# Fast-weight memory, expert feed-forward, convolution and gated recurrence

A Trainium2 kernel in raw Bass, and a series of changes to it. Each change is traced through the code, then its result is given.

The kernel is written per engine, and counting semaphores order the queues. In the first loop, T = 16 steps update four memory weight slots: the Pool engine scales slots of `Ps` into `Q` and `R` and subtracts `R` from `Q`, the tensor engine puts new gradients into PSUM banks, and the Vector engine adds `Q` and the gradients in `new_weights`. An eight-expert feed-forward follows, then 3×3 convolutions on padded images, and then a recurrence of S = 256 steps. The recurrence works in chunks of 16 steps: `inputs_part` fills one pair of PSUM banks for the next chunk while `recurrent` adds to the other pair, and the scalar and Vector engines pass gates and state back through `h_new`. The sync engine loads the inputs and stores `xs` once `x_done` is raised.

## The inputs

The reference program's inputs, by name, type and shape:

~~~text
x: float32 [4, 16, 16, 64]
L0_conv_Wq: float32 [64, 64]
L0_conv_Wk: float32 [64, 64]
L0_conv_Wv: float32 [64, 64]
L0_conv_w_lr: float32 [64]
L0_conv_w_forget: float32 [64]
L0_conv_w_eta: float32 [64]
L0_conv_w1_0: float32 [64, 128]
L0_conv_w2_0: float32 [128, 64]
L0_conv_w1_1: float32 [64, 128]
L0_conv_w2_1: float32 [128, 64]
L0_ffn_Wr: float32 [64, 8]
L0_ffn_br: float32 [8]
L0_ffn_ln_g: float32 [8, 64]
L0_ffn_ln_b: float32 [8, 64]
L0_ffn_W1: float32 [8, 64, 256]
L0_ffn_b1: float32 [8, 256]
L0_ffn_W2: float32 [8, 256, 64]
L0_ffn_b2: float32 [8, 64]
L1_conv_w1: float32 [1, 1, 64, 16]
L1_conv_b1: float32 [1, 1, 1, 16]
L1_conv_w2: float32 [3, 3, 64, 16]
L1_conv_b2: float32 [1, 1, 1, 16]
L1_conv_w3: float32 [1, 1, 64, 1]
L1_conv_b3: float32 [1, 1, 1, 1]
L1_ffn_U_i: float32 [64, 64]
L1_ffn_V_i: float32 [64, 64]
L1_ffn_b_i: float32 [64]
L1_ffn_U_f: float32 [64, 64]
L1_ffn_V_f: float32 [64, 64]
L1_ffn_b_f: float32 [64]
L1_ffn_U_c: float32 [64, 64]
L1_ffn_V_c: float32 [64, 64]
L1_ffn_b_c: float32 [64]
L1_ffn_U_o: float32 [64, 64]
L1_ffn_V_o: float32 [64, 64]
L1_ffn_b_o: float32 [64]
~~~

## The kernel

This version passes the check below. Parts that the changes do not touch are left out, as marked.

~~~python
from contextlib import ExitStack
import concourse.bass as bass
from concourse import mybir
import numpy as np
F32 = mybir.dt.float32
ALU = mybir.AluOpType
ACT = mybir.ActivationFunctionType
AX = mybir.AxisListType.X
B, T, C, D = 4, 16, 16, 64
DE = 128
NTOK = B * T * C
NT = NTOK // 128
E, H, HC = 8, 256, 2
W = 16
S = W * W
PADW = W + 2
KAPPA = 0.044715
RT2PI = float(np.sqrt(2.0 / np.pi))
CH = 16
TB = B * C
FILL, FILL_N = 3, 512
LEAD = 6
AFTER = (8, 14, 10, 4, 0, 20, 4, 28)
L2B, L2A, L1B, L1A = range(4)
GAPS = (0, 0, 0, 0, 0, 0, 0)
SQ = float(np.sqrt(3.0 * RT2PI * KAPPA))
def wide(ap, n):
    return bass.AP(ap.tensor, ap.offset, [*ap.ap, [0, n]])
def mid(ap, n):
    return bass.AP(ap.tensor, ap.offset, [ap.ap[0], [0, n], *ap.ap[1:]])
def build(nc, i_, out):
    with ExitStack() as ctx:
        def sb(name, shape):
            return ctx.enter_context(nc.sbuf_tensor(name, shape, F32))
        names = {}
        def sem(name):
            if name not in names:
                names[name] = ctx.enter_context(nc.semaphore(name))
            return names[name]
        bk = ctx.enter_context(nc.psum_tensor("bk", [128, 8, 512], F32))
# ... lines 41 to 64 left out
        b3 = sb("b3", [128, 1])
        lu = sb("lu", [D + 1, 3, D])
        lv = sb("lv", [D, 3, D])
        notfirst = sb("notfirst", [128, NT * E])
        xs = sb("xs", [128, NT, D])
# ... lines 70 to 93 left out
        KK = sb("KK", [128, NT, 2 * D])
        QV = sb("QV", [128, NT, 2 * D])
# ... lines 96 to 102 left out
        def part(base, n, k):
            return mem[:, base:base + n * k].rearrange("p (n k) -> p n k", n=n)
        WB = B * 2 * DE
        Ps = [part(0, 4, 256), part(WB, 4, 256)]
        Q = part(2 * WB, 4, 256)
        R = part(3 * WB, 4, 256)
# ... lines 109 to 121 left out
        FS = sb("FS", [128, 4, 128])
# ... lines 123 to 127 left out
        XT = KK
        x2A = sb("x2A", [128, NTOK])
        t1T = sb("t1T", [128, NTOK])
        L = sb("L", [128, NT, E])
# ... lines 132 to 153 left out
        xcT = x2A[0:D + 1]
        img = [sb(f"img{n}", [128, PADW, PADW]) for n in range(2)]
        zim = [sb(f"zim{n}", [128, PADW, PADW]) for n in range(2)]
        rz = [sb(f"rz{n}", [128, S]) for n in range(2)]
        sc0 = sb("sc0", [128, NT, D + 1])
        b3n = sb("b3n", [128, 1])
        A3 = part(3 * WB - NT * D, NT, D)
        scanned = part(3 * WB, NT, D + 1)
        prod = part(4 * WB, NT, D + 1)
        t3T = part(0, S, B)[0:D + 1]
        hist = part(S * B, S + 1, B)[0:D + 1]
        lvh = sb("lvh", [D + 1, 3, D])
        gp = sb("gp", [D, B, 3])
        og = sb("og", [D, B])
        cs = bk[0:D, 4, 0:6 * B].rearrange("p (n b k) -> p n b k", n=2, b=B)
        warm = sb("warm", [1, 2])
        idle = ctx.enter_context(nc.sbuf_tensor("idle", [128, 128 + FILL_N], mybir.dt.bfloat16))
        def inner(t):
            return t[:, 1:1 + W, 1:1 + W]
        block = ctx.enter_context(nc.Block())
        @block.sync
        def _(sp):
            sp.dma_start(xm[:, :, :], i_["xm"]).then_inc(sem("ld_x"), 16)
            for dst, key, s in ((consts[:, :], "consts", "ld_id"), (wqk[:, :], "wqk", "ld_a"), (wv[:, :], "wv", "ld_a"),
                                (wgate[:, :], "wgate", "ld_a"),
# ... lines 179 to 184 left out
                                (w3[:, :], "w3", "ld_3"), (b3[:, :], "b3", "ld_3"), (cb2[:, :], "cb2", "ld_3"),
                                (lu[:, :, :], "lu", "ld_l"), (lv[:, :, :], "lv", "ld_l"),
                                (cw[:, :, :, :], "cw", "ld_cw")):
                sp.dma_start(dst, i_[key]).then_inc(sem(s), 16)
            sp.wait_ge(sem("x_done"), 1)
            sp.dma_start(out, xs[:, :, :]).then_inc(sem("stored"), 16)
            sp.wait_ge(sem("stored"), 16)
        @block.gpsimd
        def _(pool):
            nc.gpsimd.memset(idle[:, :], 0.0)
            nc.gpsimd.memset(xnT[:, :], 0.0).then_inc(sem("idle"), 1)
            nc.gpsimd.memset(pads[:, :, :], 0.0)
            nc.gpsimd.memset(sc0[:, :, :], 0.0)
            nc.gpsimd.memset(gp[:, :, :], 0.0)
            for t in (*img, *zim):
                nc.gpsimd.memset(t[:, :, :], 0.0)
            nc.gpsimd.memset(warm[:, :], 0.0).then_inc(sem("cleared"), 1)
            def k_rows(n):
                nc.gpsimd.tensor_tensor(ktokP[:, n, :, :], mid(KK[:, n, 0:D], B), wide(mb, D), ALU.mult).then_inc(sem("ktok"), 1)
            by_row = "p w (a c) -> p w a c"
            pool.wait_ge(sem("cleared"), 1)
            pool.wait_ge(sem("ld_id"), 16)
            pool.wait_ge(sem("KK"), 1)
            k_rows(0)
            pool.wait_ge(sem("ld_m"), 16)
            pool.wait_ge(sem("rates"), 1)
            nc.gpsimd.tensor_tensor(Q[:, 2:4, :].rearrange(by_row, a=2), Ps[0][:, 2:4, :].rearrange(by_row, a=2),
                                    mid(wide(alpha1[:, 0, :], 128), 2), ALU.mult).then_inc(sem("Q1"), 1)
            nc.gpsimd.tensor_tensor(Q[:, 0:2, :].rearrange(by_row, a=B), Ps[0][:, 0:2, :].rearrange(by_row, a=B),
                                    mid(wide(alpha2[:, 0:B], D), 2), ALU.mult).then_inc(sem("Q2"), 1)
            for n in range(1, NT):
                k_rows(n)
            for t in range(1, T):
                old, new = Ps[(t - 1) % 2], Ps[t % 2]
                pool.wait_ge(sem("Q2"), t)
                nc.gpsimd.tensor_tensor(R[:, 0:2, :].rearrange(by_row, a=B), old[:, 0:2, :].rearrange(by_row, a=B),
                                        mid(wide(beta2[:, t * B:(t + 1) * B], D), 2), ALU.mult).then_inc(sem("R2"), 1)
                pool.wait_ge(sem("p20"), t)
                pool.wait_ge(sem("p21"), t)
                nc.gpsimd.tensor_tensor(Q[:, 0:2, :].rearrange(by_row, a=B), new[:, 0:2, :].rearrange(by_row, a=B),
                                        mid(wide(alpha2[:, t * B:(t + 1) * B], D), 2), ALU.mult).then_inc(sem("S2"), 1)
                pool.wait_ge(sem("S2"), t)
                pool.wait_ge(sem("R2"), t)
                nc.gpsimd.tensor_tensor(Q[:, 0:2, :], Q[:, 0:2, :], R[:, 0:2, :], ALU.subtract).then_inc(sem("Q2"), 1)
                pool.wait_ge(sem("p10"), t)
                pool.wait_ge(sem("p11"), t)
                nc.gpsimd.tensor_tensor(Q[:, 2:4, :].rearrange(by_row, a=2), new[:, 2:4, :].rearrange(by_row, a=2),
                                        mid(wide(alpha1[:, t, :], 128), 2), ALU.mult).then_inc(sem("S1"), 1)
                pool.wait_ge(sem("S1"), t)
                pool.wait_ge(sem("R1"), t)
                nc.gpsimd.tensor_tensor(Q[:, 2:4, :], Q[:, 2:4, :], R[:, 2:4, :], ALU.subtract).then_inc(sem("Q1"), 1)
            nc.gpsimd.memset(w1g[:, :, :], 0.0)
            nc.gpsimd.memset(x2A[:, :], 0.0).then_inc(sem("zeros"), 1)
            pool.wait_ge(sem("zeros"), 1)
            pool.wait_ge(sem("ld_w1"), 48)
            nc.gpsimd.tensor_tensor(w1g[0:D, :, :], w1[0:D, :, :], wide(lng[:, :], H), ALU.mult).then_inc(sem("w1g"), 1)
            pool.wait_ge(sem("f_y"), 2)
            pool.wait_ge(sem("w1g"), 1)
            nc.gpsimd.memset(W3, 0.0).then_inc(sem("zeros3"), 1)
            nc.gpsimd.memset(hist[:, :, :], 0.0).then_inc(sem("h_zeros"), 1)
        @block.tensor
        def _(pe):
            def busy(count, bank, n=512):
                for _ in range(count):
                    nc.tensor.matmul(bk[:, bank, 0:n], idle[:, 0:128], idle[:, 128:128 + n], start=True, stop=True)
# ... lines 250 to 284 left out
            def grad_w11(t):
                pe.wait_ge(sem("h1tok"), t + 1)
                pe.wait_ge(sem("datok"), t + 1)
                for p in range(2):
                    ins = nc.tensor.matmul(bk[:, 5, p * 128:(p + 1) * 128], h1tokP[t % 2][:, p, :], datok[:, :], start=True, stop=True)
                ins.then_inc(sem("dw11"), 1)
            def grad_w10(t):
                pe.wait_ge(sem("ktok"), t // 2 + 1)
                for p in range(2):
                    ins = nc.tensor.matmul(bk[:, 6, p * 128:(p + 1) * 128],
                                           ktokP[:, t // 2, 2 * p:2 * p + 2, :].rearrange("p j d -> p (j d)"), da0tok[t % 2],
                                           start=True, stop=True)
                ins.then_inc(sem("dw10"), 1)
            pe.wait_ge(sem("kblk"), 2)
            pe.wait_ge(sem("ld_m"), 16)
            for t in range(T):
# ... lines 301 to 327 left out
                else:
                    for k in range(1, T):
# ... lines 330 to 332 left out
                        if k % 8 == 7:
                            ins.then_inc(sem("gram_ps"), 1)
                pe.wait_ge(sem("h1T"), t + 1)
                if t:
                    pe.wait_ge(sem("p11"), t)
# ... lines 338 to 448 left out
            def up_proj(g):
                for c in range(HC):
                    k = g * HC + c
                    if k >= 4:
                        pe.wait_ge(sem("hT"), k - 3)
                    nc.tensor.matmul(bk[:, 4 + k % 4, :], w1g[:, g % E, c * 128:(c + 1) * 128],
                                     x2A[:, g // E * 512:(g // E + 1) * 512], start=True, stop=True).then_inc(sem("hid_ps"), 1)
            def spread(g):
                if g >= 2:
                    pe.wait_ge(sem("hw"), g - 1)
                nc.tensor.matmul(bk[:, g % 2, :], sel[:, g % E * 128:(g % E + 1) * 128], W3[:, g // E * 512:(g // E + 1) * 512],
                                 start=True, stop=True).then_inc(sem("spread"), 1)
            def down_proj(g):
                hf, e = g // E, g % E
                if e == 0:
                    nc.tensor.matmul(bk[0:D, 2 + hf, :], b2[:, :], W8T[:, hf * 512:(hf + 1) * 512], start=True, stop=False,
                                     skip_group_check=True)
                pe.wait_ge(sem("hw"), g + 1)
                for c in range(HC):
                    ins = nc.tensor.matmul(bk[c * D:(c + 1) * D, 2 + hf, :], w2[:, e, c, :], hT[:, e, c, :],
                                           start=(e == 0 and c == 1), stop=(e == E - 1), skip_group_check=True)
                ins.then_inc(sem("down"), 1)
            def back(hf):
                pe.wait_ge(sem("yT"), hf + 1)
                for j in range(4):
                    ins = nc.tensor.matmul(bk[:, 2 + hf, j * D:(j + 1) * D], yT[hf][:, j * 128:(j + 1) * 128], fold[:, :],
                                           start=True, stop=True)
                ins.then_inc(sem("back"), 1)
# ... lines 477 to 506 left out
            for g in range(2):
# ... lines 508 to 510 left out
                ins.then_inc(sem("c1out"), 1)
            def taps(bank, kind, src, first, last):
                for k in range(9):
                    ins = nc.tensor.matmul(bk[:, bank, 0:S], cw[:, kind, k, :], src[:, k // 3:k // 3 + W, k % 3:k % 3 + W],
                                           start=(first and k == 0), stop=(last and k == 8), skip_group_check=True)
                return ins
            busy(AFTER[6], 0)
# ... lines 518 to 541 left out
            gate_at = ((0, 0), (0, D), (1, 0))
            def inputs_part(chunk, g):
                k, row = gate_at[g]
                nc.tensor.matmul(bk[row:row + D, 2 * (chunk % 2) + k, 0:CH * B], lu[:, g, :], t3T[:, chunk * CH:(chunk + 1) * CH, :],
                                 start=True, stop=False, skip_group_check=True)
            def recurrent(s, g):
                k, row = gate_at[g]
                c = s % CH * B
                return nc.tensor.matmul(bk[row:row + D, 2 * (s // CH % 2) + k, c:c + B], lvh[:, g, :], hist[:, s, :],
                                        start=False, stop=True, skip_group_check=True)
            for g in range(3):
                inputs_part(0, g)
            pe.wait_ge(sem("h_zeros"), 1)
            for s in range(S):
                pe.wait_ge(sem("h_new"), s + 1)
                recurrent(s, 0)
                recurrent(s, 1).then_inc(sem("gates_ig"), 1)
                recurrent(s, 2).then_inc(sem("gate_o"), 1)
                fills = FILL
                if 2 <= s % CH < 5 and s // CH + 1 < S // CH:
                    inputs_part(s // CH + 1, s % CH - 2)
                    fills = max(fills - 1, 0)
                for _ in range(fills if s + 1 < S else 0):
                    nc.tensor.matmul(bk[0:D, 5, 0:FILL_N], idle[:, 0:D], idle[:, 128:128 + FILL_N], start=True, stop=True)
            pe.wait_ge(sem("h_new"), S + 1)
            for n in range(NT):
                b, c = n // 2, n % 2
                ins = nc.tensor.transpose(bk[:, 7, n * D:(n + 1) * D], hist[0:D, 1 + c * 128:1 + (c + 1) * 128, b], ident[0:D, 0:D])
            ins.then_inc(sem("hs_ps"), 1)
        @block.scalar
        def _(act):
            def table(f):
                nc.scalar.activation(warm[:, 0:1], warm[:, 1:2], f)
            def root(n):
                act.wait_ge(sem("var"), n)
                nc.scalar.activation(sd[:, :], rs[:, :], ACT.Sqrt).then_inc(sem("std"), 1)
# ... lines 578 to 589 left out
            for n in range(2):
                act.wait_ge(sem("glog"), n + 1)
                nc.scalar.activation(gS[:, n * 512:(n + 1) * 512], bk[0:3, 2 + n, :], ACT.Tanh, scale=0.5).then_inc(sem("gS"), 1)
            for n in range(2):
                act.wait_ge(sem("v_ps"), n + 1)
# ... lines 595 to 599 left out
            for t in range(T):
# ... lines 601 to 604 left out
                nc.scalar.activation(gT[par][:, own], bk[:, 0, 0:TB], ACT.Gelu_apprx_tanh).then_inc(sem("g0"), 1)
                nc.scalar.activation(q0[:, :], bk[:, 0, 0:TB], ACT.Square, scale=SQ).then_inc(sem("q0"), 1)
                act.wait_ge(sem("a1"), t + 1)
                nc.scalar.activation(gT[par][:, other], bk[:, 2, 0:TB], ACT.Gelu_apprx_tanh).then_inc(sem("g1"), 1)
                nc.scalar.activation(q1[:, :], bk[:, 2, 0:TB], ACT.Square, scale=SQ).then_inc(sem("q1"), 1)
                act.wait_ge(sem("w21T_ps"), t + 1)
                nc.scalar.mul(W21T[:, :, :].rearrange("p a c -> p (a c)"), bk[:, 4, 0:256], -0.5).then_inc(sem("w21T"), 1)
                act.wait_ge(sem("u1"), t + 1)
                nc.scalar.activation(t1[:, :], u1[:, :], ACT.Tanh, scale=1.0 / 3.0).then_inc(sem("t1"), 1)
                act.wait_ge(sem("u0"), t + 1)
                nc.scalar.activation(t0[:, :], u0[:, :], ACT.Tanh, scale=1.0 / 3.0).then_inc(sem("t0"), 1)
                act.wait_ge(sem("gtok_ps"), t + 1)
                nc.scalar.copy(W11T[:, :, :].rearrange("p a c -> p (a c)"), bk[:, 3, 0:256]).then_inc(sem("w11T"), 1)
                if t == 0:
                    act.wait_ge(sem("lr"), 1)
                nc.scalar.activation(gtok[:, :], bk[:, 3, 256:384], ACT.Copy, scale=lr).then_inc(sem("gtok"), 1)
                act.wait_ge(sem("hdtok_ps"), t + 1)
                nc.scalar.copy(dtokP[par][other, :, :].rearrange("p a c -> p (a c)"), bk[other, 5, 0:256]).then_inc(sem("dtok"), 1)
                act.wait_ge(sem("w20T_ps"), t + 1)
                nc.scalar.mul(W20T[:, :, :].rearrange("p a c -> p (a c)"), bk[:, 6, 256:512], 0.5).then_inc(sem("w20T"), 1)
                act.wait_ge(sem("datok_ps"), t + 1)
                nc.scalar.activation(datok[:, :], bk[:, 0, 128:256], ACT.Copy, scale=own1[:, t:t + 1]).then_inc(sem("datok"), 1)
                nc.scalar.activation(h1tokP[par][own, :, :].rearrange("p a c -> p (a c)"), bk[own, 5, 0:256], ACT.Copy,
                                     scale=lrtok[own, t:t + 1]).then_inc(sem("h1tok"), 1)
                if t + 1 < T:
                    if t:
# ... lines 631 to 637 left out
            for n in range(2):
                act.wait_ge(sem("f_a0"), n + 1)
                nc.scalar.activation(g0F[:, n * 512:(n + 1) * 512], bk[:, 2 + n, :], ACT.Gelu_apprx_tanh, scale=1.0 / B).then_inc(sem("f_g0"), 1)
            for n in range(2):
                act.wait_ge(sem("f_a1"), n + 1)
                nc.scalar.activation(g1F[:, n * 512:(n + 1) * 512], bk[:, 6 + n, :], ACT.Gelu_apprx_tanh, scale=1.0 / B).then_inc(sem("f_g1"), 1)
            table(ACT.Sqrt)
            for k, dst in enumerate((c1a, c1b, c1a)):
# ... lines 646 to 657 left out
            def gelus(g):
                if g >= E:
                    act.wait_ge(sem("down"), g - E + 1)
                for c in range(HC):
                    act.wait_ge(sem("hid_ps"), g * HC + c + 1)
                    nc.scalar.activation(hT[:, g % E, c, :], bk[:, 4 + (g * HC + c) % 4, :], ACT.Gelu).then_inc(sem("hT"), 1)
            act.wait_ge(sem("md"), 1)
            nc.scalar.activation(p1[:, :], md[:, :], ACT.Tanh, scale=0.5).then_inc(sem("p12"), 1)
            for g in range(3):
                gelus(g)
# ... lines 668 to 680 left out
            act.wait_ge(sem("ld_3"), 48)
            act.wait_ge(sem("z"), 2)
            nc.scalar.activation(rz[0][:, :], bk[:, 0, 0:S], ACT.Relu, bias=cb2[:, 0:1]).then_inc(sem("rz"), 1)
            act.wait_ge(sem("z_ps"), 4)
            nc.scalar.activation(rz[1][:, :], bk[:, 1, 0:S], ACT.Relu, bias=cb2[:, 0:1]).then_inc(sem("rz"), 1)
            root(5)
            table(ACT.Tanh)
            act.wait_ge(sem("rec_init"), 1)
            for s in range(S):
                cols = slice(s % CH * B, (s % CH + 1) * B)
                bank = 2 * (s // CH % 2)
                act.wait_ge(sem("gates_ig"), s + 1)
                nc.scalar.activation(gp[:, :, 0:2], wide(bk[0:D, bank, cols], 2), ACT.Tanh)
                nc.scalar.activation(bk[0:D, 6, 1:3 * B:3], bk[D:2 * D, bank, cols], ACT.Tanh, scale=0.5).then_inc(sem("in_gate"), 1)
                act.wait_ge(sem("gate_o"), s + 1)
                nc.scalar.activation(og[:, :], bk[0:D, bank + 1, cols], ACT.Tanh, scale=0.5)
                act.wait_ge(sem("c_new"), s + 1)
                nc.scalar.activation(bk[0:D, 6, 16:16 + B], cs[:, s % 2, :, 2], ACT.Tanh, scale=0.5).then_inc(sem("tanh_c"), 1)
        @block.vector
        def _(dve):
            links, norms = [0], [0]
            def link(ins):
                links[0] += 1
                ins.then_inc(sem("dve"), 1)
                dve.wait_ge(sem("dve"), links[0])
            def own_step(ins):
                links[0] += 1
                ins.then_inc(sem("dve"), 1)
                return links[0]
            def newton(y, v, tmp):
                link(nc.vector.tensor_tensor(tmp, y, y, ALU.mult))
                link(nc.vector.scalar_tensor_tensor(tmp, tmp, -0.5, v, ALU.mult, ALU.mult))
                link(nc.vector.scalar_tensor_tensor(y, tmp, 1.5, y, ALU.add, ALU.mult))
            def rstd():
                norms[0] += 1
                dve.wait_ge(sem("std"), norms[0])
                link(nc.vector.reciprocal(sd[:, :], sd[:, :]))
                newton(sd[:, :], rs[:, :], nt[:, 0:NT])
            def norm(src, dst, eps, signal):
# ... lines 720 to 724 left out
                link(ins)
                nc.vector.tensor_scalar(rs[:, :], mv[:, :, 1], eps, None, ALU.add).then_inc(sem("var"), 1)
                nc.vector.tensor_tensor(xc[:, :, :], src, wide(mv[:, :, 0], D), ALU.subtract)
                rstd()
                ins = nc.vector.tensor_tensor(dst, xc[:, :, :], wide(sd[:, :], D), ALU.mult)
                if signal:
                    ins.then_inc(sem(signal), 1)
# ... lines 732 to 735 left out
            link(nc.vector.tensor_reduce(qkr[:, :, :], qksq[:, :, :].rearrange("p n (a c) -> p n a c", a=2), AX, ALU.add))
            nc.vector.tensor_scalar(qkv2[:, :, :], qkr[:, :, :], 1e-24, None, ALU.max).then_inc(sem("qk_sq"), 1)
            dve.wait_ge(sem("qk_n"), 1)
            link(nc.vector.reciprocal(qkr[:, :, :], qkr[:, :, :]))
            newton(qkr[:, :, :], qkv2[:, :, :], nt[:, :].rearrange("p (n a) -> p n a", a=2))
            qk = bk[:, 4:6, :].rearrange("p k (n c) -> p k n c", n=4)
            def unit(dst, a):
                return nc.vector.tensor_tensor(dst.rearrange("p (k n) c -> p k n c", n=4), qk[:, :, :, a * D:(a + 1) * D],
                                               wide(qkr[:, :, a].rearrange("p (k n) -> p k n", n=4), D), ALU.mult)
            unit(KK[:, :, 0:D], 1)
            unit(KK[:, :, D:2 * D], 1).then_inc(sem("KK"), 1)
# ... lines 747 to 764 left out
            for j in range(2):
                r = slice(64 * j, 64 * j + 64)
                nc.vector.tensor_copy(alpha1[r, :, :], alpha2[r, :].rearrange("p (t a j) -> p t a j", a=2, j=2)[:, :, :, j])
                ins = nc.vector.tensor_copy(beta1[r, 1:, :], beta2[r, B:].rearrange("p (t a j) -> p t a j", a=2, j=2)[:, :, :, j])
            ins.then_inc(sem("rates"), 1)
            link(nc.vector.tensor_reduce(lrtok[:, :], lrsel[:, :, :], AX, ALU.add))
            link(nc.vector.tensor_copy(own1[:, :], lrtok[:, :]))
            for j in range(2):
                ins = nc.vector.memset(own1[64 * j:64 * j + 64, j::2], 1.0)
            ins.then_inc(sem("lr"), 1)
            def masked(dst, src):
                return nc.vector.tensor_tensor(dst, src.rearrange("p (a c) -> p a c", a=2), mj, ALU.mult)
            from_bank, lo = (4, 6, 5, 6), (256, 0, 0, 0)
            def new_weights(t, w, signal):
                return nc.vector.tensor_tensor(Ps[t % 2][:, w, :], Q[:, w, :], bk[:, from_bank[w], lo[w]:lo[w] + 256],
                                               ALU.add).then_inc(sem(signal), 1)
            for t in range(T):
                par = t % 2
                own, other = slice(par * TB, (par + 1) * TB), slice((1 - par) * TB, (2 - par) * TB)
                def paired(tile, half):
                    return bass.AP(tile.tensor, tile.offset + half * TB, [tile.ap[0], [128 + 32, 2], [1, 32]])
                if t:
                    dve.wait_ge(sem("Q2"), t)
                    dve.wait_ge(sem("dw21"), t)
                    new_weights(t, L2B, "p21")
                    dve.wait_ge(sem("dw20"), t)
                    new_weights(t, L2A, "p20")
                    dve.wait_ge(sem("Q1"), t)
                    dve.wait_ge(sem("dw11"), t)
                    new_weights(t, L1B, "p11")
                dve.wait_ge(sem("h1_ps"), t + 1)
                masked(paired(hdP[par], par), bk[:, 1, 0:TB]).then_inc(sem("h1T"), 1)
                if t:
                    dve.wait_ge(sem("dw10"), t)
                    new_weights(t, L1A, "p10")
                else:
                    dve.wait_ge(sem("vneg"), 2)
                dve.wait_ge(sem("h1T"), t + 1)
                nc.vector.tensor_tensor(bk[:, 1, 0:TB], vneg[:, t * TB:(t + 1) * TB], bk[:, 1, 0:TB], ALU.add).then_inc(sem("v_sub"), 1)
                if t == 0:
                    for n in range(2):
                        first = 1 - n
                        dve.wait_ge(sem("gram_ps"), n + 1)
                        nc.vector.tensor_tensor(gram[:, 8 * n + first:8 * n + 8, :],
                                                bk[:, 6 - n, first * TB:].rearrange("p (t c) -> p t c", c=TB), mid(mg, 8 - first),
                                                ALU.mult).then_inc(sem("gram"), 1)
                dve.wait_ge(sem("q0"), t + 1)
                nc.vector.scalar_tensor_tensor(u0[:, :], q0[:, :], 3.0 * RT2PI, bk[:, 0, 0:TB], ALU.add, ALU.mult).then_inc(sem("u0"), 1)
                dve.wait_ge(sem("q1"), t + 1)
                nc.vector.scalar_tensor_tensor(u1[:, :], q1[:, :], 3.0 * RT2PI, bk[:, 2, 0:TB], ALU.add, ALU.mult).then_inc(sem("u1"), 1)
# ... lines 815 to 843 left out
            dve.wait_ge(sem("dw20"), T)
            new_weights(T, L2A, "p20")
            dve.wait_ge(sem("dw21"), T)
            new_weights(T, L2B, "p21")
            dve.wait_ge(sem("Q1"), T)
            dve.wait_ge(sem("dw11"), T)
# ... lines 850 to 853 left out
            PT = Ps[T % 2]
            link(nc.vector.tensor_tensor(FS[:, :, :], PT[:, :, 0:128], PT[:, :, 128:256], ALU.add))
            nc.vector.tensor_tensor(FW20[:, :, :], mid(FS[:, L2A, 0:D], 2), mid(FS[:, L2A, D:2 * D], 2), ALU.add)
            link(nc.vector.tensor_tensor(FW21[:, :], FS[:, L2B, 0:D], FS[:, L2B, D:2 * D], ALU.add))
            nc.vector.tensor_scalar(FW21[:, :], FW21[:, :], 1.0 / B, None, ALU.mult).then_inc(sem("FW"), 1)
            dve.wait_ge(sem("zeros"), 1)
            nc.vector.memset(x2A[D:D + 1, :], 1.0).then_inc(sem("x2A"), 1)
# ... lines 861 to 867 left out
            for n in range(2):
# ... lines 869 to 871 left out
                link(ins)
            link(norm(xs[:, :, :], XT[:, :, D:2 * D], 1e-5, None))
            link(nc.vector.tensor_tensor(st[:, :], sd[:, :], sd[:, :], ALU.mult))
            link(nc.vector.tensor_tensor(rs[:, :], mv[:, :, 1], st[:, :], ALU.mult))
            nc.vector.tensor_scalar(rs[:, :], rs[:, :], 1e-5, None, ALU.add).then_inc(sem("var"), 1)
            rstd()
            nc.vector.tensor_tensor(XT[:, :, 0:D], XT[:, :, D:2 * D], wide(sd[:, :], D), ALU.mult).then_inc(sem("XT"), 1)
            for n in range(2):
                dve.wait_ge(sem("XT_ps"), n + 1)
# ... lines 881 to 883 left out
            def first_max(src, m, pick):
                link(nc.vector.tensor_reduce(m[:, :], src[:, :, :], AX, ALU.max))
                link(nc.vector.tensor_tensor(eq[:, :, :], src[:, :, :], wide(m[:, :], E), ALU.is_equal))
                flat = "p n e -> p (n e)"
                link(nc.vector.tensor_tensor_scan(cum[:, :, :].rearrange(flat), notfirst[:, :], eq[:, :, :].rearrange(flat),
                                                  0.0, ALU.mult, ALU.add))
                link(nc.vector.scalar_tensor_tensor(pick[:, :, :], cum[:, :, :], 1.0, eq[:, :, :], ALU.is_equal, ALU.mult))
# ... lines 891 to 895 left out
            nc.vector.tensor_scalar(p2[:, :], p1[:, :], -0.5, 0.5, ALU.mult, ALU.add)
            link(nc.vector.tensor_scalar(p1[:, :], p1[:, :], 0.5, 0.5, ALU.mult, ALU.add))
            link(nc.vector.tensor_tensor(pick1[:, :, :], pick1[:, :, :], wide(p1[:, :], E), ALU.mult))
            link(nc.vector.tensor_tensor(pick2[:, :, :], pick2[:, :, :], wide(p2[:, :], E), ALU.mult))
            nc.vector.tensor_tensor(W8[:, :, :], pick1[:, :, :], pick2[:, :, :], ALU.add).then_inc(sem("W8"), 1)
            nc.vector.tensor_tensor(fold[:, :], ident[:, 0:D], ident[:, D:2 * D], ALU.add)
            link(nc.vector.tensor_tensor(pick3[:, :], ident[:, 0:E], ident[:, 32:32 + E], ALU.add))
            link(nc.vector.tensor_tensor(pick3[:, :], pick3[:, :], ident[:, 64:64 + E], ALU.add))
            nc.vector.tensor_copy(sel.rearrange("p (e m) -> p e m", e=E), wide(pick3[:, :], 128)).then_inc(sem("sel"), 1)
            nc.vector.memset(t3T[D:D + 1, :, :], 1.0).then_inc(sem("t3T"), 1)
            dve.wait_ge(sem("ld_l"), 32)
            nc.vector.memset(lvh[D:D + 1, :, :], 0.0)
            nc.vector.tensor_scalar(lvh[0:D, :, :], lv[:, :, :], 0.5, None, ALU.mult)
            dve.wait_ge(sem("ld_3"), 48)
            nc.vector.tensor_scalar(b3n[:, :], b3[:, :], -1.0, None, ALU.mult)
            dve.wait_ge(sem("zeros3"), 1)
            def split(n):
                cols = slice(n * 512, (n + 1) * 512)
                dve.wait_ge(sem("W8T"), n + 1)
                link(nc.vector.tensor_copy(W3[0:E, cols], W8T[:, cols]))
                link(nc.vector.tensor_tensor(rest[32:32 + E, cols], W8T[:, cols], W3[0:E, cols], ALU.subtract))
                link(nc.vector.tensor_copy(W3[32:32 + E, cols], rest[32:32 + E, cols]))
                nc.vector.tensor_tensor(W3[64:64 + E, cols], rest[32:32 + E, cols], W3[32:32 + E, cols],
                                        ALU.subtract).then_inc(sem("W3"), 1)
            split(0)
            def add_back(hf):
                dve.wait_ge(sem("back"), hf + 1)
                link(nc.vector.tensor_tensor(xs[:, 4 * hf:4 * hf + 4, :], xs[:, 4 * hf:4 * hf + 4, :],
                                             bk[:, 2 + hf, 0:4 * D].rearrange("p (n d) -> p n d", n=4), ALU.add))
# ... lines 925 to 939 left out
            nc.vector.tensor_tensor(xs[:, :, :], xs[:, :, :], xn[:, :, :], ALU.add)
            for k, (need, bank) in enumerate(((1, 0), (2, 0), (3, 1))):
                dve.wait_ge(sem("z_ps"), need)
                nc.vector.tensor_scalar(inner(zim[bank]), bk[:, bank, 0:S].rearrange("p (y x) -> p y x", x=W), cb2[:, 0:1], None,
                                        ALU.add).then_inc(sem("z"), 1)
            for g in range(2):
# ... lines 946 to 951 left out
            link(nc.vector.tensor_reduce(st[:, :], prod[:, :, 1:D + 1], AX, ALU.add))
            link(nc.vector.tensor_scalar(prod[:, :, 0:1], wide(st[:, :], 1), -1.0, b3n[:, 0:1], ALU.mult, ALU.add))
            link(nc.vector.tensor_tensor_scan(scanned[:, :, :].rearrange("p n d -> p (n d)"), sc0[:, :, :].rearrange("p n d -> p (n d)"),
                                              prod[:, :, :].rearrange("p n d -> p (n d)"), 0.0, ALU.mult, ALU.subtract))
            link(nc.vector.tensor_tensor(xs[:, :, :], xs[:, :, :], scanned[:, :, 0:D], ALU.add))
            norm(xs[:, :, :], xn[:, :, :], 1e-5, "ln")
            for n in range(2):
                dve.wait_ge(sem("t3T_ps"), n + 1)
                for c in range(2):
                    ins = nc.vector.tensor_copy(
                        t3T[0:D, c * 128:(c + 1) * 128, 2 * n:2 * n + 2].rearrange("p s b -> p b s"),
                        bk[0:D, 4 + n, :].rearrange("p (b c s) -> p b c s", b=2, c=2)[:, :, c, :])
                ins.then_inc(sem("t3T"), 1)
            link(nc.vector.memset(bk[0:D, 6, 0:32], 0.0))
            nc.vector.memset(bk[0:D, 6, 2:3 * B:3], 1.0).then_inc(sem("rec_init"), 1)
            nc.vector.memset(og[:, :], 0.0).then_inc(sem("h_new"), 1)
            flat3 = "p b k -> p (b k)"
            for s in range(S):
                c_t = cs[:, s % 2, :, :]
                dve.wait_ge(sem("in_gate"), s + 1)
                if s:
                    dve.wait_ge(sem("hc"), s)
                nc.vector.tensor_tensor_scan(c_t.rearrange(flat3), bk[0:D, 6, 0:3 * B], gp[:, :, :].rearrange(flat3),
                                             0.0, ALU.mult, ALU.add).then_inc(sem("c_new"), 1)
                dve.wait_ge(sem("tanh_c"), s + 1)
                nc.vector.scalar_tensor_tensor(hist[0:D, s + 1, :], og[:, :], 1.0, bk[0:D, 6, 16:16 + B],
                                               ALU.add, ALU.mult).then_inc(sem("h_new"), 1)
                if s + 1 < S:
                    dve.wait_ge(sem("h_new"), s + 2)
                    nc.vector.scalar_tensor_tensor(gp[:, :, 2], hist[0:D, s + 1, :], 0.5, c_t[:, :, 2], ALU.mult,
                                                   ALU.mult).then_inc(sem("hc"), 1)
            dve.wait_ge(sem("hs_ps"), 1)
            nc.vector.scalar_tensor_tensor(xs[:, :, :], bk[:, 7, :].rearrange("p (n d) -> p n d", n=NT), 0.5, xs[:, :, :],
                                           ALU.mult, ALU.add).then_inc(sem("x_done"), 1)
def layouts(a):
    f = np.float32
    x = np.asarray(a["x"], f)
    o = {"x": np.ascontiguousarray(x.reshape(NT, 128, D).transpose(1, 0, 2))}
    xm = x.reshape(B, NT, 2, C, D).transpose(2, 0, 3, 1, 4)
    o["xm"] = xm.reshape(128, NT, D)
    half = np.arange(128) // 64
    b_of = np.arange(128) % 64 // 16
    col = np.arange(64)
    o["consts"] = np.concatenate([np.eye(128, dtype=f), half[:, None] == col[None, :] // 16 % 2, b_of[:, None] == col[None, :] // 16,
                                  b_of[:, None] == np.arange(B)[None, :],
                                  (half * B + b_of)[:, None] == np.arange(2 * B)[None, :]], axis=1).astype(f)
    pad = ((0, 128 - D), (0, 0))
    o["wqk"] = np.pad(np.concatenate([a["L0_conv_Wq"], a["L0_conv_Wk"]], axis=1), pad)
# ... lines 1000 to 1002 left out
    o["gaff"] = np.array([[0.5 / C, 0.5], [-0.5 / C, 0.5], [lr * 0.5 / C, lr * 0.5]], f)
    o["gsel"] = np.repeat(np.eye(3, dtype=f)[:, :, None], 128, axis=2)
    twice = [np.tile(np.asarray(a["L0_conv_" + w], f), k) for w, k in
             (("w2_1", (1, 4)), ("w2_0", (1, 4)), ("w1_1", (2, 2)), ("w1_0", (2, 2)))]
    o["memw"] = np.stack(twice, axis=1)
    o["wr"] = np.asarray(a["L0_ffn_Wr"])
    o["br"] = np.repeat(np.asarray(a["L0_ffn_br"])[None, :], 128, axis=0)
    o["lng"] = np.asarray(a["L0_ffn_ln_g"]).T
    o["lnb"] = np.concatenate([np.asarray(a["L0_ffn_ln_b"]).T, np.ones((1, E), f)], axis=0)
    o["w1"] = np.concatenate([np.asarray(a["L0_ffn_W1"]).transpose(1, 0, 2), np.asarray(a["L0_ffn_b1"])[None]], axis=0)
    o["w2"] = np.asarray(a["L0_ffn_W2"]).reshape(E, HC, 128, D).transpose(2, 0, 1, 3)
    o["b2"] = np.asarray(a["L0_ffn_b2"])
# ... lines 1015 to 1019 left out
    for g in range(4):
        ps[g] = np.eye(D + 1, dtype=f)
        ps[g][:, 16 * g:16 * g + 16] = np.concatenate([w1, b1[None, :]], axis=0)
    o["c1p"] = ps.transpose(2, 0, 1)
    o["c1last"] = ps[3]
# ... lines 1025 to 1039 left out
    o["cb2"] = np.tile(np.asarray(a["L1_conv_b2"]).reshape(16), 8)[:, None]
# ... lines 1041 to 1045 left out
def kernel(**inputs):
# ... lines 1047 to 1050 left out
    for name, v in layouts(inputs).items():
        arrays[f"in_{name}"] = v
        aps[name] = nc.dram_tensor(f"in_{name}", v.shape, mybir.dt.from_np(v.dtype), kind="ExternalInput").ap()
    out = nc.dram_tensor("out", (128, NT, D), F32, kind="ExternalOutput").ap()
# ... lines 1055 to 1059 left out
~~~

## The check

Each version is built for the chip and then run in the instruction-level simulator with its race detector on. The run must end, and the outputs must be finite and agree with the reference within bounds. A version can fail by a data race (a PSUM bank conflict among them), a semaphore race, a deadlock, NaN or inf, wrong values, a read of memory that it has not written, or a refusal by the build. The simulator fills memory that was never written with NaN and refuses most reads of bytes that still belong to an earlier tile.

## Change 1, to the kernel above

~~~diff
--- before.py
+++ after.py
@@ -21,7 +21,7 @@
 FILL, FILL_N = 3, 512
 LEAD = 6
 AFTER = (8, 14, 10, 4, 0, 20, 4, 28)
-L2B, L2A, L1B, L1A = range(4)
+L2B, L1B, L2A, L1A = range(4)
 GAPS = (0, 0, 0, 0, 0, 0, 0)
 SQ = float(np.sqrt(3.0 * RT2PI * KAPPA))
 def wide(ap, n):
@@ -774,7 +774,7 @@
             ins.then_inc(sem("lr"), 1)
             def masked(dst, src):
                 return nc.vector.tensor_tensor(dst, src.rearrange("p (a c) -> p a c", a=2), mj, ALU.mult)
-            from_bank, lo = (4, 6, 5, 6), (256, 0, 0, 0)
+            from_bank, lo = (4, 5, 6, 6), (256, 0, 0, 0)
             def new_weights(t, w, signal):
                 return nc.vector.tensor_tensor(Ps[t % 2][:, w, :], Q[:, w, :], bk[:, from_bank[w], lo[w]:lo[w] + 256],
                                                ALU.add).then_inc(sem(signal), 1)
~~~

The change renumbers the memory weight slots so that `L1B` takes slot 1 and `L2A` takes slot 2, and reorders `from_bank` to match. Two things are to be checked: whether the slices `0:2` and `2:4` of `Ps`, `Q` and `R` on the Pool engine cover the layers whose rates and semaphores they use, and whether the stacking order of `memw` in `layouts` agrees with the slot numbers.

On the Pool engine slots `0:2` of `Ps`, `Q` and `R` use `alpha2` and `beta2` and wait on `p20` and `p21`; slots `2:4` use `alpha1` and wait on `p10` and `p11`. The diff gives slot 1 to `L1B`, which signals `p11`, and slot 2 to `L2A`, which signals `p20`.

At t = 1 the Vector queue runs `L2B` (`p21` becomes 1) and `L2A` (`p20` becomes 1). Only after that come its waits on `Q1` and `dw11` and `new_weights(t, L1B, "p11")`, which reads `Q[:, 1, :]`. The Pool's waits on `p20` and `p21` are met by then, so the multiply into `Q[:, 0:2, :]` that increments `S2` may overwrite slot 1 around that read. `Q1` reached 1 before the loop and does not cover this write. Nothing orders the two: a data race.

`memw` still stacks `w2_1`, `w2_0`, `w1_1`, `w1_0`, so index 1 is `w2_0` where the slot is now `L1B`. That second fault spoils values, which are compared only after the run; the race is met first, at t = 1.

Verdict: it fails with a data race.

Result: the version failed with a data race.

~~~text
RaceCondition: Single-core race (core 0)
READ(mem) without proper synchronization with prior op WRITE(mem) which is Pool instruction #27, but this READ is only synchronized with Pool instructions through #18.
Prior Instruction I-111 :  PL TensorTensor wait:S[p21]>=1 out=[dt.float32@mem_set+2048:[[5120, 128], [1, 512]]] in=[dt.float32@mem_set+1024:[[5120, 128], [1, 512]], dt.float32@alpha2_set+4:[[64, 128], [0, 2], [1, 4], [0, 64]]] op=AluOpType.mult  update:S[S2]++1
Current Instruction I-6005 : DVE TensorTensor wait:S[dw11]>=1 out=[dt.float32@mem_set+1280:[[5120, 128], [1, 256]]] in=[dt.float32@mem_set+2304:[[5120, 128], [1, 256]], dt.float32@bk_set+2560:[[4096, 128], [1, 256]]] op=AluOpType.add  update:S[p11]++1
~~~

## Change 2, to the kernel above

~~~diff
--- before.py
+++ after.py
@@ -799,7 +799,6 @@
                     new_weights(t, L1A, "p10")
                 else:
                     dve.wait_ge(sem("vneg"), 2)
-                dve.wait_ge(sem("h1T"), t + 1)
                 nc.vector.tensor_tensor(bk[:, 1, 0:TB], vneg[:, t * TB:(t + 1) * TB], bk[:, 1, 0:TB], ALU.add).then_inc(sem("v_sub"), 1)
                 if t == 0:
                     for n in range(2):
~~~

The change removes the Vector engine's wait on `h1T` before the in-place addition of `vneg` into `bk[:, 1, 0:TB]`. Two things are to be checked: whether the read of `bk[:, 1, 0:TB]` by `masked` is ordered before the addition's write to those columns without that wait, and whether every reader of `hdP[par]` is still ordered after the write that increments `h1T`.

`masked(paired(hdP[par], par), bk[:, 1, 0:TB])` reads 64 columns of bank 1 and writes `hdP[par]`. The addition reads `vneg` and the same 64 columns and writes those columns back. It takes nothing that `masked` wrote, so the pair is a write after a read, both on the Vector queue. For t ≥ 1 `new_weights(t, L1A, "p10")` stands between them and writes only `Ps`. The Trainium skill's "VectorE: DVE Perf Modes" page names the same-engine read-after-write as the unsafe case; operands enter at the head of the eight-stage pipe and results leave at its end. The addition itself reads the same 64 columns that it overwrites, and that read is queued behind the one by `masked`. The first place likely holds.

`masked` keeps `.then_inc(sem("h1T"), 1)`, one increment per t and 16 in all. The tensor engine keeps its own `pe.wait_ge(sem("h1T"), t + 1)`. The removed line held the Vector queue alone, and the printed Vector instructions that follow it, `v_sub`, `gram`, `u0` and `u1`, have no `hdP` operand.

Verdict: it passes the check.

Result: the version passed the check.

## Change 3, to the kernel above

~~~diff
--- before.py
+++ after.py
@@ -558,8 +558,8 @@
                 recurrent(s, 1).then_inc(sem("gates_ig"), 1)
                 recurrent(s, 2).then_inc(sem("gate_o"), 1)
                 fills = FILL
-                if 2 <= s % CH < 5 and s // CH + 1 < S // CH:
-                    inputs_part(s // CH + 1, s % CH - 2)
+                if s % CH in (2, 6, 10) and s // CH + 1 < S // CH:
+                    inputs_part(s // CH + 1, s % CH // 4)
                     fills = max(fills - 1, 0)
                 for _ in range(fills if s + 1 < S else 0):
                     nc.tensor.matmul(bk[0:D, 5, 0:FILL_N], idle[:, 0:D], idle[:, 128:128 + FILL_N], start=True, stop=True)
~~~

The change issues the three `inputs_part` calls for the next chunk at steps 2, 6 and 10 of a chunk instead of 2, 3 and 4. Two things are to be checked: whether each `start=True` write falls where no pending read or open accumulation needs its bank and quadrants, and whether `s % CH // 4` names each gate once, before the next chunk's first `recurrent`.

`inputs_part(s // CH + 1, ...)` writes the pair of the other parity: banks 2 and 3 while an even chunk runs, 0 and 1 while an odd one runs. `recurrent` and the scalar engine's gate reads use the running pair. The target pair was last read at step 15 of the chunk before, three steps ahead of the earliest call. `pe.wait_ge(sem("h_new"), s + 1)` needs the `hist` write of step s − 1, which waits for `tanh_c` at s, an activation queued behind those reads. In chunk 0 no call moves earlier: 2, 6, 10 against 2, 3, 4. By the Trainium skill's PSUM page a first matmul clears bits over its bank and the quadrants written. Gates 0 and 1 share a bank on rows 0–63 and 64–127, and gate 2 has the next bank, so no call clears another's bits.

2 // 4, 6 // 4 and 10 // 4 are 0, 1 and 2, so each gate is named once. Step 10 precedes the next chunk's first `recurrent`, and matmuls complete in program order. `t3T` fills elements 0–1023 of `mem` and `hist` starts at 1024, so the late reads find it intact.

Verdict: it passes the check.

Result: the version passed the check.
